# A change to a kernel

A Trainium2 kernel in Tile. Each change is traced through the code before it is run; then its result is given, and at the end why.

## The reference

~~~python
import numpy as np
import jax
import jax.numpy as jnp
def _softmax(x, axis=-1):
    return jax.nn.softmax(x, axis=axis)
def _gelu(x):
    return jax.nn.gelu(x, approximate=True)
def _silu(x):
    return jax.nn.silu(x)
def _sigmoid(x):
    return jax.nn.sigmoid(x)
def _layernorm(x, axis=-1, eps=1e-05):
    m = jnp.mean(x, axis=axis, keepdims=True)
    v = jnp.var(x, axis=axis, keepdims=True)
    return (x - m) / jnp.sqrt(v + eps)
def _scatter_add(tgt, idx, src, axis=0):
    return tgt.at[idx].add(src)
def _segment_sum(src, seg, n):
    return jax.ops.segment_sum(src, seg, n)
kernel_name = 'mk_seq_preln_d1_jaxref_r4_f66671'
def setup_inputs(seed: int=0):
    np.random.seed(seed)
    _w = jnp.asarray
    def _L0_attn_setup():
        import jax, jax.numpy as jnp
        import numpy as np
        import math
        N_HEAD = 16
        N_EMBD = 256
        HEAD_D = N_EMBD // N_HEAD
        BASE = 2500
        def rope(Y):
            d = Y.shape[-1]
            t = Y.shape[-2]
            theta = BASE ** (-2.0 * jnp.arange(d // 2, dtype=Y.dtype) / d)
            theta2 = jnp.concatenate([theta, theta], axis=0)
            pos = jnp.arange(1, t + 1, dtype=Y.dtype)
            C = pos[:, None] * theta2[None, :]
            cos, sin = (jnp.cos(C), jnp.sin(C))
            Y2 = jnp.concatenate([-Y[..., d // 2:], Y[..., :d // 2]], axis=-1)
            return Y * cos + Y2 * sin
        key = jax.random.key(seed)
        ks = jax.random.split(key, 9)
        s = 0.02
        x = jax.random.normal(ks[0], (4, 512, N_EMBD), dtype=jnp.float32)
        Wq = jax.random.normal(ks[1], (N_EMBD, N_EMBD), dtype=jnp.float32) * s
        bq = jnp.zeros((N_EMBD,), dtype=jnp.float32)
        Wk = jax.random.normal(ks[2], (N_EMBD, N_EMBD), dtype=jnp.float32) * s
        bk = jnp.zeros((N_EMBD,), dtype=jnp.float32)
        Wv = jax.random.normal(ks[3], (N_EMBD, N_EMBD), dtype=jnp.float32) * s
        bv = jnp.zeros((N_EMBD,), dtype=jnp.float32)
        Wo = jax.random.normal(ks[4], (N_EMBD, N_EMBD), dtype=jnp.float32) * s
        bo = jnp.zeros((N_EMBD,), dtype=jnp.float32)
        return {'x': x, 'Wq': Wq, 'bq': bq, 'Wk': Wk, 'bk': bk, 'Wv': Wv, 'bv': bv, 'Wo': Wo, 'bo': bo}
    _L0_attn_in = _L0_attn_setup()
    def _L0_ffn_setup():
        import jax, jax.numpy as jnp
        import numpy as np
        BLOCK = 16
        _GRID = jnp.array([0.0, 0.5, 1.0, 1.5, 2.0, 3.0, 4.0, 6.0], dtype=jnp.float32)
        _MID = jnp.array([0.25, 0.75, 1.25, 1.75, 2.5, 3.5, 5.0], dtype=jnp.float32)
        def fp4_quant_dequant(x):
            shape = x.shape
            xb = x.reshape(shape[:-1] + (shape[-1] // BLOCK, BLOCK))
            scale = jnp.max(jnp.abs(xb), axis=-1, keepdims=True) / 6.0
            scale = jnp.maximum(scale, jnp.float32(1e-12))
            xn = xb / scale
            idx = jnp.searchsorted(_MID, jnp.abs(xn))
            q = _GRID[idx] * jnp.sign(xn) * scale
            return q.reshape(shape)
        def fp4_linear(x, w):
            xq = fp4_quant_dequant(x)
            wq = fp4_quant_dequant(w)
            return jnp.einsum('bsk,nk->bsn', xq, wq)
        key = jax.random.key(seed)
        k1, k2, k3, k4 = jax.random.split(key, 4)
        H, I = (256, 704)
        x = jax.random.normal(k1, (4, 1024, H), dtype=jnp.float32)
        w_gate = jax.random.normal(k2, (I, H), dtype=jnp.float32) * 0.02
        w_up = jax.random.normal(k3, (I, H), dtype=jnp.float32) * 0.02
        w_down = jax.random.normal(k4, (H, I), dtype=jnp.float32) * 0.02
        return {'x': x, 'w_gate': w_gate, 'w_up': w_up, 'w_down': w_down}
    _L0_ffn_in = _L0_ffn_setup()
    _d = {'L0_attn_x': _L0_attn_in['x'], 'L0_attn_Wq': _L0_attn_in['Wq'], 'L0_attn_bq': _L0_attn_in['bq'], 'L0_attn_Wk': _L0_attn_in['Wk'], 'L0_attn_bk': _L0_attn_in['bk'], 'L0_attn_Wv': _L0_attn_in['Wv'], 'L0_attn_bv': _L0_attn_in['bv'], 'L0_attn_Wo': _L0_attn_in['Wo'], 'L0_attn_bo': _L0_attn_in['bo'], 'L0_ffn_w_gate': _L0_ffn_in['w_gate'], 'L0_ffn_w_up': _L0_ffn_in['w_up'], 'L0_ffn_w_down': _L0_ffn_in['w_down']}
    _x0 = _d['L0_attn_x']
    _d['L0_attn_x'] = jax.random.normal(jax.random.fold_in(jax.random.key(seed), 1), (2, 2048, 256), dtype=_x0.dtype)
    del _x0
    return _d
def reference(L0_attn_x, L0_attn_Wq, L0_attn_bq, L0_attn_Wk, L0_attn_bk, L0_attn_Wv, L0_attn_bv, L0_attn_Wo, L0_attn_bo, L0_ffn_w_gate, L0_ffn_w_up, L0_ffn_w_down):
    def _L0_attn_ref(x, Wq, bq, Wk, bk, Wv, bv, Wo, bo):
        import jax, jax.numpy as jnp
        import numpy as np
        import math
        N_HEAD = 16
        N_EMBD = 256
        HEAD_D = N_EMBD // N_HEAD
        BASE = 2500
        def rope(Y):
            d = Y.shape[-1]
            t = Y.shape[-2]
            theta = BASE ** (-2.0 * jnp.arange(d // 2, dtype=Y.dtype) / d)
            theta2 = jnp.concatenate([theta, theta], axis=0)
            pos = jnp.arange(1, t + 1, dtype=Y.dtype)
            C = pos[:, None] * theta2[None, :]
            cos, sin = (jnp.cos(C), jnp.sin(C))
            Y2 = jnp.concatenate([-Y[..., d // 2:], Y[..., :d // 2]], axis=-1)
            return Y * cos + Y2 * sin
        b, t, _ = x.shape
        def split_heads(y):
            return y.reshape(b, t, N_HEAD, HEAD_D).transpose(0, 2, 1, 3)
        q = split_heads(x @ Wq.T + bq)
        k = split_heads(x @ Wk.T + bk)
        v = split_heads(x @ Wv.T + bv)
        q, k = (rope(q), rope(k))
        scale = math.sqrt(HEAD_D)
        att = jnp.einsum('bhqd,bhkd->bhqk', q, k) / scale
        mask = jnp.tril(jnp.ones((t, t), dtype=bool))
        att = jnp.where(mask, att, -jnp.inf)
        att = jax.nn.softmax(att, axis=-1)
        y = jnp.einsum('bhqk,bhkd->bhqd', att, v)
        y = y.transpose(0, 2, 1, 3).reshape(b, t, N_EMBD)
        return y @ Wo.T + bo
    def _L0_ffn_ref(x, w_gate, w_up, w_down):
        import jax, jax.numpy as jnp
        import numpy as np
        BLOCK = 16
        _GRID = jnp.array([0.0, 0.5, 1.0, 1.5, 2.0, 3.0, 4.0, 6.0], dtype=jnp.float32)
        _MID = jnp.array([0.25, 0.75, 1.25, 1.75, 2.5, 3.5, 5.0], dtype=jnp.float32)
        def fp4_quant_dequant(x):
            shape = x.shape
            xb = x.reshape(shape[:-1] + (shape[-1] // BLOCK, BLOCK))
            scale = jnp.max(jnp.abs(xb), axis=-1, keepdims=True) / 6.0
            scale = jnp.maximum(scale, jnp.float32(1e-12))
            xn = xb / scale
            idx = jnp.searchsorted(_MID, jnp.abs(xn))
            q = _GRID[idx] * jnp.sign(xn) * scale
            return q.reshape(shape)
        def fp4_linear(x, w):
            xq = fp4_quant_dequant(x)
            wq = fp4_quant_dequant(w)
            return jnp.einsum('bsk,nk->bsn', xq, wq)
        gate = fp4_linear(x, w_gate)
        y = fp4_linear(x, w_up)
        h = jax.nn.silu(gate) * y
        return fp4_linear(h, w_down)
    x = L0_attn_x
    x = x + _L0_attn_ref(_layernorm(x, axis=-1), L0_attn_Wq, L0_attn_bq, L0_attn_Wk, L0_attn_bk, L0_attn_Wv, L0_attn_bv, L0_attn_Wo, L0_attn_bo)
    x = x + _L0_ffn_ref(_layernorm(x, axis=-1), L0_ffn_w_gate, L0_ffn_w_up, L0_ffn_w_down)
    return x
_drawn_inputs = setup_inputs
def setup_inputs(seed=0):
    import zlib
    import numpy as np
    out = dict(_drawn_inputs(seed))
    spreads = {'L0_attn_bq': (0.0, 0.8),
     'L0_attn_bk': (0.0, 0.8),
     'L0_attn_bv': (0.0, 0.3),
     'L0_attn_bo': (0.0, 0.1)}
    factors = {'L0_attn_Wq': 8.0, 'L0_attn_Wk': 8.0, 'L0_attn_Wv': 8.0}
    for name, (base, spread) in spreads.items():
        noise = np.random.default_rng([zlib.crc32(name.encode()), seed]).standard_normal(out[name].shape)
        drawn = base * np.exp(spread * noise) if base else spread * noise
        out[name] = jnp.asarray(drawn.astype(out[name].dtype))
    for name, factor in factors.items():
        out[name] = (out[name] * factor).astype(out[name].dtype)
    return out
~~~

## The kernel

This version passes the check below. Parts that the changes do not touch are left out, as marked.

~~~python
from contextlib import ExitStack
import concourse.bass as bass
import concourse.tile as tile
from concourse import mybir
# ... lines 5 to 11 stand in the diff
ALU = mybir.AluOpType
AX = mybir.AxisListType
PSUM = bass.MemoryType.PSUM
# ... lines 15 to 25 stand in the diff
NEG = -1.0e30
# ... lines 27 to 32 stand in the diff
    mybir.EngineType.Activation,
    mybir.EngineType.Pool,
)
# ... lines 36 to 53 stand in the diff
    tc: tile.TileContext,
    x: bass.AP,
    wq: bass.AP,
    bq: bass.AP,
    wk: bass.AP,
    bk: bass.AP,
    wv: bass.AP,
    bv: bass.AP,
    wo: bass.AP,
    bo: bass.AP,
    w_gate: bass.AP,
    w_up: bass.AP,
    w_down: bass.AP,
    rope: bass.AP,
    out: bass.AP,
):
    nc = tc.nc
    B, T, E = x.shape
    I = w_gate.shape[0]
    NT = T // P
    NC = T // CH
    KE = E // P
# ... lines 76 to 90 stand in the diff
    ps_a = ctx.enter_context(tc.tile_pool(name="ps_a", bufs=1, space=PSUM))
    ps_m = ctx.enter_context(tc.tile_pool(name="ps_m", bufs=1, space=PSUM))
# ... lines 93 to 101 stand in the diff
                in_=part,
# ... lines 103 to 134 stand in the diff
        nc.scalar.dma_start(
            brows[i * NBLK : (i + 1) * NBLK], vec.rearrange("(n o) -> n o", n=NBLK)
        )
    bvb = const.tile([P, E], F32, name="bvb")
    bob = const.tile([P, E], F32, name="bob")
    nc.scalar.dma_start(bvb, bv.partition_broadcast(P))
    nc.scalar.dma_start(bob, bo.partition_broadcast(P))
# ... lines 142 to 150 stand in the diff
    wgT = const.tile([P, KE, I], F32, name="wgT")
    wuT = const.tile([P, KE, I], F32, name="wuT")
    wdT = const.tile([P, KI, E], F32, name="wdT")
    def small(cols, name):
        return ps_m.tile([P, CH], F32, tag="pm", name=name)[:, :cols]
    last = {}
    seen = 0
    def in_order():
        nonlocal seen
        made = nc.cur_bb.bb.instructions
        new = []
        for ins in reversed(made):
            if len(new) == len(made) - seen:
                break
            new.append(ins)
        for ins in reversed(new):
            if ins.engine not in ORDERED:
                continue
            if ins.engine in last:
                tc.add_manual_dep(
                    ins,
                    last[ins.engine],
                    mybir.DependencyInfo(
                        mybir.DependencyClass.NoSync, mybir.DependencyReason.DATA
                    ),
                    reason="order of tracing",
                )
            last[ins.engine] = ins.name
        seen = len(made)
    def deviation(pool, src):
# ... lines 181 to 184 left out
        nc.vector.bn_stats(stats, src)
        nc.vector.bn_aggr(mv, stats)
        nc.gpsimd.tensor_scalar(ve, mv[:, 1:2], LN_EPS, 1.0, ALU.add, ALU.mult)
        nc.gpsimd.tensor_tensor(rstd, ve, minus_half, ALU.pow)
        return mv, rstd
    def normed(dst, src, mv, rstd):
        nc.vector.tensor_scalar(dst, src, mv[:, 0:1], rstd, ALU.subtract, ALU.mult)
    def fp4(src, engine=nc.gpsimd, step_of=None):
        r, n = src.shape
        nb = n // BLOCK
        def blocks(t):
            return t.rearrange("p (n k) -> p n k", k=BLOCK)
        def spread(t):
            return t.unsqueeze(2).to_broadcast([r, nb, BLOCK])
        scale = ffn.tile([P, nb], F32, tag=f"scale{n}", name="scale")[:r]
        def scaled():
            inv = ffn.tile([P, nb], F32, tag=f"inv{n}", name="inv")[:r]
            nc.vector.tensor_reduce(
                scale, blocks(src), AX.X, ALU.max, apply_absolute_value=True
            )
            nc.vector.tensor_scalar(scale, scale, 1.0 / 6.0, 1e-12, ALU.mult, ALU.max)
            nc.vector.reciprocal(inv, scale)
            nc.gpsimd.tensor_scalar(inv, inv, NUDGE, 1.0, ALU.mult, ALU.mult)
            engine.tensor_tensor(blocks(src), blocks(src), spread(inv), ALU.mult)
        def rounded():
            if step_of:
                step = step_of("step")[:r, :n]
            else:
                step = ffn.tile([P, I], F32, tag="step", name="step", bufs=1)[:r, :n]
            nc.vector.tensor_scalar(
                step.bitcast(I32), src.bitcast(I32), EXPONENT, None, ALU.bitwise_and
            )
            nc.vector.tensor_scalar(step, step, 1.0, MAGIC, ALU.max, ALU.mult)
            engine.tensor_tensor(src, src, step, ALU.add)
# ... lines 219 to 226 stand in the diff
        pt = small(KE * E, "ptw").rearrange("p (k r o) -> p k r o", k=KE, r=KE)
        for k in range(KE):
            for r in range(KE):
                nc.tensor.transpose(pt[:, k, r, :], raw[:, r, k * P : (k + 1) * P], ident)
        put(pt.rearrange("p k r o -> p k (r o)"))
    def load_rounded(w, row, rows, col, cols, put):
        st = {}
        def load():
            raw = ffn.tile([P, E], F32, tag="xn", name="wr", bufs=2)[:rows, :cols]
            nc.sync.dma_start(raw, w[row : row + rows, col : col + cols])
            st["raw"] = raw
            st["scaled"], st["rounded"] = fp4(raw)
        def turn():
            pt = small(KE * P, "ptr").rearrange("p (k o) -> p k o", k=KE)
            for k in range(0, cols, P):
                n = min(P, cols - k)
                nc.tensor.transpose(
                    pt[:n, k // P, :rows], st["raw"][:, k : k + n], ident[:rows, :rows]
                )
            put(pt)
        return [
            (0, load),
            (3, lambda: st["scaled"]()),
            (2, lambda: st["rounded"]()),
            (4, turn),
        ]
    def weight_items():
        items = []
        for w, wT in ((w_gate, wgT), (w_up, wuT)):
            for row in range(0, I, P):
                rows = min(P, I - row)
                def put(pt, wT=wT, row=row, rows=rows):
                    nc.scalar.copy(wT[:, :, row : row + rows], pt[:, :, :rows])
                items.append(load_rounded(w, row, rows, 0, E, put))
        for row in range(0, E, P):
            for col in range(0, I, E):
                cols = min(E, I - col)
                def put(pt, row=row, col=col, cols=cols):
                    for k in range(0, cols, P):
                        n = min(P, cols - k)
                        nc.scalar.copy(
                            wdT[:n, (col + k) // P, row : row + P], pt[:n, k // P, :]
# ... lines 269 to 275 stand in the diff
            t = c * TPC + i
            if i == 0:
                xnTs[b, c] = pre.tile([P, KE, CH], F32, tag="xnT", name="xnT")
            st[i] = pre.tile([P, E], F32, tag="xn", name="xin", bufs=3)
            nc.sync.dma_start(st[i], x[b, t * P : (t + 1) * P, :])
        def spread(i):
            st[i] = st[i], *deviation(pre, st[i])
        def norm(i):
            st[i], *by = st[i]
            normed(st[i], st[i], *by)
        def turn(i):
            pt = small(KE * P, "ptx").rearrange("p (k o) -> p k o", k=KE)
            for k in range(KE):
                nc.tensor.transpose(pt[:, k, :], st[i][:, k * P : (k + 1) * P], ident)
            nc.scalar.copy(xnTs[b, c][:, :, i * P : (i + 1) * P], pt)
        steps = []
        for i in range(TPC + 3):
            for what, lag in ((turn, 3), (norm, 2), (spread, 1), (load, 0)):
                if 0 <= i - lag < TPC:
                    steps.append((1, lambda what=what, at=i - lag: what(at)))
        return steps
    def project_steps(b, c, blk):
        cols = slice(blk * P, (blk + 1) * P)
        st = {}
# ... lines 300 to 305 stand in the diff
                rope[:, c * 2 * CH : (c + 1) * 2 * CH],
            )
# ... lines 308 to 316 stand in the diff
                    lhsT=wqkT[:, k, i, cols],
                    rhs=xnT[:, k, :],
# ... lines 319 to 370 stand in the diff
                for k in range(KE):
                    nc.tensor.matmul(
                        pv[:, i, :],
                        lhsT=xnTs[b, c][:, k, i * P : (i + 1) * P],
                        rhs=wvT[:, k, cols],
                        start=(k == 0),
                        stop=(k == KE - 1),
                    )
            nc.vector.tensor_tensor(
                vs[c, blk][:, : TPC * HEADS * AUG].rearrange(
                    "p (i h e) -> p i h e", i=TPC, e=AUG
                )[:, :, :, 1:],
                pv.rearrange("p i (h e) -> p i h e", e=HD),
                bvb[:, cols]
                .rearrange("p (h e) -> p h e", e=HD)
                .unsqueeze(1)
                .to_broadcast([P, TPC, HEADS, HD]),
                ALU.add,
            )
        return [
            (0, begin),
            (4, lambda: product(0)),
            (1.5, lambda: turned(0)),
            (4.5, lambda: laid_out(0)),
            (4, lambda: product(1)),
            (1.5, lambda: turned(1)),
# ... lines 397 to 478 stand in the diff
            jj = (j % TPC) * P
# ... lines 480 to 501 stand in the diff
                st["av"] = ps_a.tile([P, CH], F32, tag="av", name="av")
            v = vs[j // TPC, g // 2]
            off = offset(j)
            for d in range(2):
                for h in range(2):
# ... lines 507 to 514 stand in the diff
                    )
        def close():
            st["avs"] = att.tile([P, CH], F32, tag="avs", name="avs", bufs=1)
            nc.scalar.copy(st["avs"], st["av"])
        def divide():
            pt = small(CH, "pty").rearrange("p (i s d) -> p i s d", i=TPC, s=GROUP)
            for i in range(TPC):
                nc.tensor.transpose(
                    pt[:, i].rearrange("p s d -> p (s d)"),
                    st["avs"][:, i * P : (i + 1) * P],
                    ident,
                )
            den = att.tile([P, TPC, GROUP, 1], F32, tag="den", name="den")
            nc.vector.reciprocal(den, pt[:, :, :, 0:1])
            if g == 0:
                rows[b, c] = att.tile([P, TPC, E], F32, tag="y", name="y")
            wide = GROUP * HD
            nc.vector.tensor_tensor(
                rows[b, c][:, :, g * wide : (g + 1) * wide].rearrange(
                    "p i (s d) -> p i s d", d=HD
                ),
                pt[:, :, :, 1:AUG],
                den.to_broadcast([P, TPC, GROUP, HD]),
                ALU.mult,
# ... lines 539 to 550 stand in the diff
        for k0 in range(0, n, CH):
            pt = small(CH, "pth").rearrange("p (k o) -> p k o", o=P)
            full = min(TPC, (n - k0) // P)
            rest = min(CH, n - k0) - full * P
            for k in range(full + (rest > 0)):
                m = P if k < full else rest
                at = k0 + k * P
                nc.tensor.transpose(pt[:m, k, :], src[:, at : at + m], ident)
            k1 = k0 // P
            nc.scalar.copy(dst[:, k1 : k1 + full, :], pt[:, :full, :])
            if rest:
                nc.scalar.copy(dst[:rest, k1 + full, :], pt[:rest, full, :])
    def ffn_steps(b, c, i, last=False):
        st = {}
        t = c * TPC + i
        own = None
        def token(slot, tag, bufs):
            nonlocal own
# ... lines 569 to 575 stand in the diff
                return ffn.tile([P, KI * P], F32, tag=tag, name=tag, bufs=1)
            return exps.tile([P, 2 * CH], F32, tag="ex", name=tag)[:, : KI * P]
        def load():
            st["x0"] = token(0, "x0", 1)
            nc.sync.dma_start(st["x0"], x[b, t * P : (t + 1) * P, :])
        def turn_attended():
            nc.gpsimd.tensor_tensor(st["x0"], st["x0"], bob, ALU.add)
            st["yT"] = token(1, "xT", 2).rearrange("p (k o) -> p k o", k=KE)
            transposed(rows[b, c][:, i, :], st["yT"])
        def attended():
            po = small(E, "po")
            for k in range(KE):
                nc.tensor.matmul(
                    po,
                    lhsT=st["yT"][:, k, :],
                    rhs=woT[:, k, :],
                    start=(k == 0),
                    stop=(k == KE - 1),
                )
            st["x1"] = token(2, "x1", 2)
            nc.vector.tensor_tensor(st["x1"], po, st["x0"], ALU.add)
            st["by"] = deviation(ffn, st["x1"])
        def scaled():
            st["xn"] = token(3, "xn", 2)
            normed(st["xn"], st["x1"], *st["by"])
            first, st["rounded"] = fp4(
                st["xn"], step_of=(lambda _: token(0, "x0", 1)) if last else None
            )
            first()
        def turn_normed():
            st["xrT"] = token(1, "xT", 2).rearrange("p (k o) -> p k o", k=KE)
            transposed(st["xn"], st["xrT"])
        def gated(wT, what):
            pg = ps_s.tile([P, 2, CH], F32, tag="ps", name="pg")
            for half in range(2):
                for k in range(KE):
                    nc.tensor.matmul(
                        pg[:, half, :IH],
                        lhsT=st["xrT"][:, k, :],
                        rhs=wT[:, k, half * IH : (half + 1) * IH],
                        start=(k == 0),
                        stop=(k == KE - 1),
                    )
            if what == "gate":
                st["h"] = wide("h")[:, :I].rearrange("p (a n) -> p a n", a=2)
                nc.scalar.activation(st["h"], pg[:, :, :IH], AF.Tanh, scale=0.5)
                nc.vector.scalar_tensor_tensor(
                    st["h"], st["h"], 1.0, pg[:, :, :IH], ALU.add, ALU.mult
                )
            else:
                nc.vector.scalar_tensor_tensor(
                    st["h"], pg[:, :, :IH], 0.5, st["h"], ALU.mult, ALU.mult
# ... lines 628 to 634 left out
        def turn_gated():
            st["hrT"] = wide("hrT").rearrange("p (k o) -> p k o", k=KI)
            transposed(st["hf"][:, :CH], st["hrT"])
        def turn_rest():
            transposed(st["hf"][:, CH:], st["hrT"][:, TPC:, :])
        def down():
            po = small(E, "pd")
# ... lines 642 to 650 left out
            nc.vector.tensor_tensor(st["x1"], po, st["x1"], ALU.add)
# ... lines 652 to 654 left out
            (3, turn_attended),
            (1.5, attended),
            (3, scaled),
            (2, lambda: st["rounded"]()),
            (4, turn_normed),
            (1.5, lambda: gated(wgT, "gate")),
            (2, lambda: gated(wuT, "up")),
            (2, scaled_gated),
            (3, lambda: st["rounded"]()),
            (6, turn_gated),
            (1, turn_rest),
            (1.5, down),
        ]
    order = [(b, c) for b in range(B) for c in range(NC)]
    slots = NG * len(order)
    def run(steps):
        for step in steps:
            step()
            in_order()
    def placed(steps, lo, hi):
        lags = [lag for lag, _ in steps]
        lags[0] = 0
        at, out = 0, []
        for lag, step in zip(lags, (step for _, step in steps)):
# ... lines 679 to 684 stand in the diff
        if n:
# ... lines 686 to 703 stand in the diff
            divides.append(divide)
# ... lines 705 to 711 stand in the diff
        k, blk = divmod(m, NBLK)
        at, use = place[2 * m - 2], place[2 * m]
        lo = max(done, at + 0.3 * (place[2 * m - 1] - at))
        hi = use - 0.5
        if blk == 0:
            side += placed(norm_steps(*order[k]), done, lo)
        steps = project_steps(*order[k], blk)
        if order[k][1] == 0 and k:
            free = (place[2 * m - 1] + place[2 * m]) / 2
            side += placed(steps[:6], lo, free - 0.1)
            side += placed(steps[6:], free, free + 0.2)
        else:
            side += placed(steps, lo, hi)
        done = hi
    items = weight_items()
    share = 8.0 / (len(items) + 1)
    for i, steps in enumerate(items):
        side += placed(steps, i * share, (i + 1.9) * share)
    raw_o = []
    side.append((0.2, lambda: raw_o.append(load_plain(wo, "y", att))))
# ... lines 732 to 738 stand in the diff
    for k in range(len(order) - 1):
        lo = max(at, ready[k])
        last_k = NC - 1 if k < NC - 1 else len(order) - 1
        until = ready[last_k] if k < NC - 1 else end
        at = lo + (until - lo) / (last_k - k)
        if NG * k + 10 < slots:
            at = min(at, lo + (place[NG * k + 10] - lo) / 0.85)
        share = (at - lo) / TPC
        for i in range(TPC):
            side += placed(
                ffn_steps(*order[k], i), lo + i * share, lo + (i + 1.25) * share
# ... lines 750 to 759 stand in the diff
    pt = small(2 * NBLK, "ptb")
    nc.tensor.transpose(pt, brows, ident[: 2 * NBLK, : 2 * NBLK])
    nc.scalar.copy(bqk.rearrange("p a b -> p (a b)"), pt)
    run(rest[3:])
    transpose_plain(raw_k, lambda pt: nc.scalar.copy(wqkT[:, :, 1, :], pt))
    run([steps[1]])
    transpose_plain(raw_v, lambda pt: nc.scalar.copy(wvT, pt))
    run(steps[2:])
    run(step for _, step in sorted(main + side, key=lambda at: at[0]))
    tail = []
    at = [0, 0, 1.5, 5.5, 8, 11, 12, 14.5, 17.3, 20, 26.7, 27.2, 28.2]
    for i in range(TPC):
        for n, (_, step) in enumerate(ffn_steps(*order[-1], i, True)):
            tail.append((at[n] + i * (3.5 if n < 6 else 9.5), step))
    run(step for _, step in sorted(tail, key=lambda at: at[0]))
def rope_table(t):
    import numpy as np
    half = HD // 2
    theta = np.float32(ROPE_BASE) ** (
        np.float32(-2.0) * np.arange(half, dtype=np.float32) / np.float32(HD)
    )
    theta = np.concatenate([theta, theta]).astype(np.float32)
    angle = np.arange(1, t + 1, dtype=np.float32)[:, None] * theta[None, :]
    sign = np.where(np.arange(HD) < half, -1.0, 1.0).astype(np.float32)
    both = np.stack([np.cos(angle), np.sin(angle) * sign], axis=1).astype(np.float32)
    both = both.reshape(t // CH, CH, 2, HD).transpose(3, 0, 2, 1).reshape(HD, -1)
    return np.ascontiguousarray(np.tile(both, (P // HD, 1)))
# ... lines 787 to 800 left out
def kernel(**inputs):
# ... lines 802 to 811 left out
    for name, a in given.items():
        arrays[f"in_{name}_dram"] = a
        args.append(
# ... lines 815 to 818 left out
    args.append(
# ... lines 820 to 825 left out
~~~

## The check

Each version is built for the chip and then run in the instruction-level simulator with its race detector on. The run must end, and the outputs must be finite and agree with the reference within bounds. A version can fail by a data race, a semaphore race, a deadlock, NaN or inf, wrong values, a read of memory that it has not written, or a refusal by the build. The simulator fills memory that was never written with NaN and refuses most reads of bytes that still belong to an earlier tile. Tile gives a tile its slot at its first write; tiles of one tag take their slots in the order in which the code first writes them, while other ready work may be reordered; a deadlock over slots is found when the kernel is built. The race detector takes semaphore waits and drains, with what follows from them, as order. Queue order serves between TensorE's matmuls and transposes, except in the row-tile case below; on another engine it does not order a compute instruction's write after an earlier compute instruction's read, whatever the distance. It also counts as data races, when nothing orders them, two engines on one PSUM bank and 32-partition quadrant, reads included; two matmuls from different row tiles of one tiling mode into one bank and quadrant; and two Pool instructions in which different Q7 cores both read or both write the same 16 partitions, the cores being counted from each operand's start partition. A wait on an engine's compute instruction covers its earlier compute instructions. Most reads of SBUF or PSUM bytes last written under another tensor's name are refused, padding included.

## Change 1, to the kernel above

~~~diff
--- before.py
+++ after.py
@@ -5,7 +5,6 @@
 from concourse._compat import with_exitstack
 from concourse.masks import make_identity
 F32 = mybir.dt.float32
-F32R = mybir.dt.float32r
 BF16 = mybir.dt.bfloat16
 I32 = mybir.dt.int32
 AF = mybir.ActivationFunctionType
@@ -15,11 +14,10 @@
 P = 128
 N_HEAD = 16
 HD = 16
-SLOT = 32
-STRIP = 64
+STRIP = 32
+PARTS = 128 // STRIP
 GROUP = 4
 NG = N_HEAD // GROUP
-NDUO = N_HEAD // 2
 AUG = HD + 1
 ROPE_BASE = 2500
 LN_EPS = 1e-5
@@ -27,6 +25,7 @@
 CH = 512
 TPC = CH // P
 BLOCK = 16
+QRING = 6
 ORDERED = (
     mybir.EngineType.PE,
     mybir.EngineType.DVE,
@@ -36,18 +35,6 @@
 MAGIC = 1.5 * 2.0**22
 EXPONENT = 0x7F800000
 NUDGE = 1.0 - 1.5 * 2.0**-23
-def merged(*lists):
-    lists = [x for x in lists if x]
-    done = [0] * len(lists)
-    out = []
-    while any(d < len(x) for d, x in zip(done, lists)):
-        i = min(
-            (i for i in range(len(lists)) if done[i] < len(lists[i])),
-            key=lambda i: (done[i] + 0.5) / len(lists[i]),
-        )
-        out.append(lists[i][done[i]])
-        done[i] += 1
-    return out
 @with_exitstack
 def layer_kernel(
     ctx: ExitStack,
@@ -76,15 +63,10 @@
     KI = -(-I // P)
     IH = I // 2
     NBLK = E // P
-    DUOS = NDUO // NBLK
     HEADS = N_HEAD // NBLK
     const = ctx.enter_context(tc.tile_pool(name="const", bufs=1))
-    qry = ctx.enter_context(tc.tile_pool(name="qry", bufs=5))
-    spill = ctx.enter_context(
-        tc.tile_pool(name="spill", bufs=4, space=bass.MemoryType.DRAM)
-    )
     att = ctx.enter_context(tc.tile_pool(name="att", bufs=2))
-    exps = ctx.enter_context(tc.tile_pool(name="exps", bufs=4))
+    exps = ctx.enter_context(tc.tile_pool(name="exps", bufs=6))
     pre = ctx.enter_context(tc.tile_pool(name="pre", bufs=1))
     ffn = ctx.enter_context(tc.tile_pool(name="ffn", bufs=2))
     ps_s = ctx.enter_context(tc.tile_pool(name="ps_s", bufs=3, space=PSUM))
@@ -93,9 +75,9 @@
     ident = const.tile([P, P], F32, name="ident")
     make_identity(nc, ident)
     def triangle(name, sign):
-        full = pre.tile([P, 2, P], F32, tag="xnT", name="tri")
+        full = pre.tile([P, PARTS, P], F32, tag="xnT", name="tri")
         nc.gpsimd.memset(full, 0.0)
-        for strip in range(2):
+        for strip in range(PARTS):
             part = full[strip * STRIP : (strip + 1) * STRIP]
             nc.gpsimd.affine_select(
                 out=part,
@@ -103,32 +85,30 @@
                 compare_op=ALU.is_ge,
                 fill=NEG,
                 base=0,
-                pattern=[[-sign * STRIP, 2], [sign, P]],
+                pattern=[[-sign * STRIP, PARTS], [sign, P]],
                 channel_multiplier=-sign,
             )
-        t = const.tile([P, 2, P], BF16, name=name)
+        t = const.tile([P, PARTS, P], BF16, name=name)
         nc.vector.tensor_copy(t, full)
         return t
     mask_q = triangle("mask_q", 1)
     mask_k = triangle("mask_k", -1)
     pick = const.tile([P, STRIP], BF16, name="pick")
-    for strip in range(2):
+    for strip in range(PARTS):
         rows = slice(strip * STRIP, (strip + 1) * STRIP)
         nc.vector.tensor_copy(pick[rows], ident[rows, rows])
-    less = []
-    for d in range(2):
-        flat = pre.tile([P, P], F32, tag="cs", name="flat")
-        nc.gpsimd.memset(flat, 0.0)
-        for h in range(2):
-            r = STRIP * h + SLOT * d
-            nc.gpsimd.memset(flat[r : r + SLOT], -1.0)
-        t = const.tile([P, P], F32R, name=f"less{d}")
-        nc.vector.tensor_copy(t, flat)
-        less.append(t)
     minus_half = const.tile([P, 1], F32, name="minus_half")
     nc.gpsimd.memset(minus_half, -0.5)
-    mslots = const.tile([P, TPC, GROUP, SLOT], F32, name="mslots")
-    nc.gpsimd.memset(mslots, 0.0)
+    mslots = []
+    for n in range(2):
+        t = const.tile([P, TPC, GROUP, STRIP], F32, name=f"mslots{n}")
+        nc.gpsimd.memset(t, 0.0)
+        mslots.append(t)
+    qring = []
+    for n in range(QRING):
+        t = const.tile([P, CH], F32, name=f"qT{n}")
+        nc.gpsimd.memset(t, 0.0)
+        qring.append(t)
     bqk = const.tile([P, 2, NBLK], F32, name="bqk")
     brows = pre.tile([2 * NBLK, P], F32, tag="xn", name="brows", bufs=3)
     for i, vec in enumerate((bq, bk)):
@@ -142,9 +122,10 @@
     kTs, vs = {}, {}
     for c in range(NC):
         for blk in range(NBLK):
-            kTs[c, blk] = const.tile([P, DUOS, CH], F32R, name=f"kT{c}_{blk}")
             v = const.tile([P, TPC * HEADS * AUG + HD], F32, name=f"v{c}_{blk}")
             vs[c, blk] = v
+        for g in range(NG):
+            kTs[c, g] = const.tile([P, CH], F32, name=f"kT{c}_{g}")
     wqkT = const.tile([P, KE, 2, E], F32, name="wqkT")
     wvT = const.tile([P, KE, E], F32, name="wvT")
     woT = const.tile([P, KE, E], F32, name="woT")
@@ -219,8 +200,8 @@
             engine.tensor_tensor(src, src, step, ALU.subtract)
             engine.tensor_tensor(blocks(src), blocks(src), spread(scale), ALU.mult)
         return scaled, rounded
-    def load_plain(w, tag, pool=pre):
-        raw = pool.tile([P, KE, E], F32, tag=tag, name="wraw")
+    def load_plain(w, tag, pool=pre, bufs=None):
+        raw = pool.tile([P, KE, E], F32, tag=tag, name="wraw", bufs=bufs)
         nc.sync.dma_start(raw, w.rearrange("(r p) i -> p r i", p=P))
         return raw
     def transpose_plain(raw, put):
@@ -269,7 +250,8 @@
                         )
                 items.append(load_rounded(w_down, row, P, col, cols, put))
         return items
-    xnTs, qTs = {}, {}
+    xnTs, qTs, maxima = {}, {}, {}
+    groups = [(b, c, g) for b in range(B) for c in range(NC) for g in range(NG)]
     def norm_steps(b, c):
         st = {}
         def load(i):
@@ -300,6 +282,8 @@
         def begin():
             if b == 0:
                 nc.gpsimd.memset(vs[c, blk], 1.0)
+                for g in range(2 * blk, 2 * blk + 2):
+                    nc.gpsimd.memset(kTs[c, g], -1.0)
             st["cs"] = pre.tile([P, 2, CH], F32, tag="cs", name="cs")
             nc.sync.dma_start(
                 st["cs"].rearrange("p s q -> p (s q)"),
@@ -308,9 +292,7 @@
         def product(i):
             xnT = xnTs[b, c]
             pj = ps_s.tile([P, 2, CH], F32, tag="ps", name="pj")[:, 0, :]
-            qb = pre.tile([P, CH], F32, tag="high", name="qb")
-            t1 = pre.tile([P, CH], F32, tag="t1", name="t1")
-            t2 = pre.tile([P, CH], F32R, tag="t2", name="t2")
+            qb = pre.tile([P, CH], F32, tag="qb", name="qb")
             for k in range(KE):
                 nc.tensor.matmul(
                     pj,
@@ -319,52 +301,28 @@
                     start=(k == 0),
                     stop=(k == KE - 1),
                 )
-            bias = bqk[:, i, blk : blk + 1]
-            nc.scalar.activation(qb, pj, AF.Identity, bias=bias)
-            nc.vector.scalar_tensor_tensor(
-                t1, pj, bias, st["cs"][:, 0, :], ALU.add, ALU.mult
-            )
-            st["turned"] = qb, t1, t2
+            nc.scalar.activation(qb, pj, AF.Identity, bias=bqk[:, i, blk : blk + 1])
+            st["qb"] = qb
         def turned(i):
-            qb, t1, t2 = st["turned"]
-            swapped = t2.bitcast(F32)
-            nc.vector.stream_shuffle(swapped, qb, [n ^ (HD // 2) for n in range(32)])
-            nc.gpsimd.tensor_tensor(swapped, swapped, st["cs"][:, 1, :], ALU.mult)
-            nc.gpsimd.tensor_tensor(t1, t1, swapped, ALU.add)
+            t1 = pre.tile([P, CH], F32, tag="t1", name="t1", bufs=2)
+            t2 = pre.tile([P, CH], F32, tag="t2", name="t2")
+            nc.vector.stream_shuffle(t2, st["qb"], [n ^ (HD // 2) for n in range(32)])
+            nc.gpsimd.tensor_tensor(t1, st["qb"], st["cs"][:, 0, :], ALU.mult)
+            nc.gpsimd.tensor_tensor(t2, t2, st["cs"][:, 1, :], ALU.mult)
+            nc.gpsimd.tensor_tensor(t1, t1, t2, ALU.add)
+            st["turned"] = t1
         def laid_out(i):
-            _, t1, t2 = st["turned"]
-            high = pre.tile([P, CH], F32R, tag="high", name="high")
-            nc.scalar.copy(high, t1)
-            nc.gpsimd.tensor_tensor(t2, t1, high.bitcast(F32), ALU.subtract)
-            parts = spill.tile([DUOS, 2, 2, HD, CH], F32, tag="parts", name="parts")
-            for part, src in enumerate((high, t2)):
-                nc.sync.dma_start(
-                    parts[:, :, part].rearrange("d h e q -> (d h) e q"), src.bitcast(F32)
-                )
-            per = DUOS // 2
-            if i == 0:
-                for half in range(2):
-                    qTs[b, c, 2 * blk + half] = qry.tile(
-                        [P, per, CH], F32R, tag="qT", name="qT"
+            for g in range(2 * blk, 2 * blk + 2):
+                if i == 0:
+                    n = groups.index((b, c, g))
+                    assert n < QRING or groups[n - QRING] in maxima
+                    qTs[b, c, g] = qring[n % QRING]
+                dst = kTs[c, g] if i else qTs[b, c, g]
+                for s in range(GROUP):
+                    at = HD * (GROUP * (g % 2) + s)
+                    nc.sync.dma_start(
+                        dst[STRIP * s : STRIP * s + HD], st["turned"][at : at + HD]
                     )
-            for h in range(2):
-                for half in range(2):
-                    at = STRIP * h + SLOT * half
-                    if i == 0:
-                        for pair in range(2):
-                            nc.sync.dma_start(
-                                qTs[b, c, 2 * blk + pair][at : at + SLOT].bitcast(F32),
-                                parts[per * pair : per * (pair + 1), h].rearrange(
-                                    "d s e q -> (s e) d q"
-                                ),
-                            )
-                    else:
-                        src = parts[:, h, half].rearrange("d e q -> e d q")
-                        for twice in range(2):
-                            to = at + HD * twice
-                            nc.sync.dma_start(
-                                kTs[c, blk][to : to + HD].bitcast(F32), src
-                            )
         def values():
             pv = small(CH, "pv").rearrange("p (i o) -> p i o", i=TPC)
             for i in range(TPC):
@@ -397,82 +355,84 @@
             (4.5, lambda: laid_out(1)),
             (1, values),
         ]
-    def strips(t, h, *rest):
-        return t[(slice(STRIP * h, STRIP * (h + 1)), *rest)]
-    def masked(sc, h, col, mask):
-        for half in range(2):
-            at = STRIP * half
-            nc.tensor.matmul(
-                sc[:, h, col + at : col + at + STRIP],
-                lhsT=strips(mask, h, half),
-                rhs=strips(pick, h),
-                start=False,
-                stop=(half == 1),
-            )
-    maxima = {}
+    def strip(t, s, rows, *rest):
+        return t[(slice(STRIP * s, STRIP * s + rows), *rest)]
+    def masked(sc, d, col, mask):
+        for u in range(PARTS):
+            at = col + STRIP * u
+            for h in range(2):
+                nc.tensor.matmul(
+                    sc[:, h, at : at + STRIP],
+                    lhsT=strip(mask, 2 * d + h, STRIP, u),
+                    rhs=strip(pick, 2 * d + h, STRIP),
+                    start=False,
+                    stop=(u == PARTS - 1),
+                )
+    half_used = 1
+    def half_of(pair):
+        nonlocal half_used
+        half_used = pair.pop(pair.index(1 - half_used) if 1 - half_used in pair else 0)
+        return half_used
     def max_steps(b, c, g):
         steps = []
         st = {}
-        def one(i, kc, d):
+        slots = mslots[g % 2]
+        def one(i, kc, pair):
             qT = qTs[b, c, g]
-            kT = kTs[kc, g // 2]
-            if "mx" not in st:
-                st["mx"] = att.tile([P, TPC, 2, 2], F32, tag="mx", name="mx")
-            if (kc, d) == (0, 0) and c:
-                st["parts"] = att.tile([P, 2, 2, NC], F32, tag="parts", name="parts", bufs=3)
-            duo = 2 * (g % 2) + d
+            kT = kTs[kc, g]
+            if kc == 0 and len(pair) == 2 and c:
+                st["parts"] = att.tile([P, GROUP, NC], F32, tag="parts", name="parts", bufs=3)
+            d = half_of(pair)
+            heads = slice(2 * d, 2 * d + 2)
             cols = CH if kc < c else (i + 1) * P
             sc = ps_s.tile([P, 2, CH], F32, tag="ps", name="sc")
             for h in range(2):
                 nc.tensor.matmul(
                     sc[:, h, :cols],
-                    lhsT=strips(qT, h, d, slice(i * P, (i + 1) * P)),
-                    rhs=strips(kT, h, duo, slice(0, cols)),
+                    lhsT=strip(qT, 2 * d + h, HD, slice(i * P, (i + 1) * P)),
+                    rhs=strip(kT, 2 * d + h, HD, slice(0, cols)),
                     start=True,
                     stop=(kc < c),
                 )
             if kc == c:
-                for h in range(2):
-                    masked(sc, h, cols - P, mask_q)
-            dst = st["mx"][:, i, :, d : d + 1] if c == 0 else st["parts"][:, :, d, kc : kc + 1]
+                masked(sc, d, cols - P, mask_q)
+            dst = st["parts"][:, heads, kc] if c else slots[:, i, heads, HD]
             nc.vector.tensor_reduce(dst, sc[:, :, :cols], AX.X, ALU.max)
-            if c and (kc, d) == (c, 1):
+            if c and kc == c and not pair:
                 nc.vector.tensor_reduce(
-                    st["mx"][:, i].rearrange("p h d -> p (h d)"),
-                    st["parts"][:, :, :, : c + 1].rearrange("p h d k -> p (h d) k"),
-                    AX.X,
-                    ALU.max,
-                )
-        def split():
-            mx = st["mx"].rearrange("p i h d -> p i (h d)")
-            nc.vector.tensor_copy(mslots[:, :, :, 0].bitcast(F32R), mx)
-            nc.vector.tensor_tensor(mslots[:, :, :, 1], mx, mslots[:, :, :, 0], ALU.subtract)
+                    slots[:, i, :, HD], st["parts"][:, :, : c + 1], AX.X, ALU.max
+                )
         def turn():
-            pt = small(CH, "ptm").rearrange("p (i q) -> p i q", i=TPC)
+            pt = small(CH, "ptm")
+            nc.tensor.matmul(pt, lhsT=ident, rhs=qTs[b, c, g], start=True, stop=False)
             for i in range(TPC):
-                nc.tensor.transpose(
-                    pt[:, i, :], mslots[:, i].rearrange("p s d -> p (s d)"), ident
-                )
-            mT = att.tile([P, CH], F32R, tag="mT", name="mT")
-            nc.scalar.copy(mT, pt.rearrange("p i q -> p (i q)"))
-            maxima[b, c, g] = mT
+                nc.tensor.matmul(
+                    pt[:, i * P : (i + 1) * P],
+                    lhsT=slots[:, i].rearrange("p s d -> p (s d)"),
+                    rhs=ident,
+                    start=False,
+                    stop=(i == TPC - 1),
+                )
+            qm = att.tile([P, CH], F32, tag="qm", name="qm", bufs=3)
+            nc.scalar.copy(qm, pt)
+            maxima[b, c, g] = qm
         for i in range(TPC):
             for kc in range(c + 1):
-                for d in range(2):
-                    steps.append(lambda i=i, kc=kc, d=d: one(i, kc, d))
-        return steps, split, turn
+                pair = [0, 1]
+                for _ in range(2):
+                    steps.append(lambda i=i, kc=kc, pair=pair: one(i, kc, pair))
+        return steps, turn
     rows = {}
     def value_steps(b, c, g):
         nk = TPC * (c + 1)
         st = {}
         def offset(j):
             return max(0, j - TPC * c) * P
-        def score(j, d):
-            qT = qTs[b, c, g]
-            kT = kTs[j // TPC, g // 2]
-            mT = maxima[b, c, g]
+        def score(j, pair):
+            kT = kTs[j // TPC, g]
+            qm = maxima[b, c, g]
+            d = half_of(pair)
             off = offset(j)
-            duo = 2 * (g % 2) + d
             sc = ps_s.tile([P, 2, CH], F32, tag="ps", name="sx")
             ex = exps.tile([P, 2, CH], F32, tag="ex", name="ex")
             st[j, d] = ex
@@ -480,22 +440,13 @@
             for h in range(2):
                 nc.tensor.matmul(
                     sc[:, h, off:],
-                    lhsT=strips(kT, h, duo, slice(jj, jj + P)),
-                    rhs=strips(qT, h, d, slice(off, CH)),
+                    lhsT=strip(kT, 2 * d + h, AUG, slice(jj, jj + P)),
+                    rhs=strip(qm, 2 * d + h, AUG, slice(off, CH)),
                     start=True,
-                    stop=False,
-                )
-            for h in range(2):
-                nc.tensor.matmul(
-                    sc[:, h, off:],
-                    lhsT=strips(less[d], h),
-                    rhs=strips(mT, h, slice(off, CH)),
-                    start=False,
                     stop=(j < TPC * c),
                 )
             if j >= TPC * c:
-                for h in range(2):
-                    masked(sc, h, off, mask_k)
+                masked(sc, d, off, mask_k)
             nc.scalar.activation(ex[:, :, off:], sc[:, :, off:], AF.Exp, scale=HD**-0.5)
         def weigh(j):
             if j == 0:
@@ -507,8 +458,8 @@
                     s = 2 * d + h
                     at = ((j % TPC) * HEADS + GROUP * (g % 2) + s) * AUG
                     nc.tensor.matmul(
-                        st["av"][SLOT * s : SLOT * (s + 1), off:],
-                        lhsT=v[:, at : at + SLOT],
+                        st["av"][STRIP * s : STRIP * (s + 1), off:],
+                        lhsT=v[:, at : at + STRIP],
                         rhs=st[j, d][:, h, off:],
                         start=(j == 0),
                         stop=(j == nk - 1),
@@ -539,12 +490,13 @@
             )
         steps = []
         for j in range(nk):
-            for d in range(2):
-                steps.append(lambda j=j, d=d: score(j, d))
+            pair = [0, 1]
+            for _ in range(2):
+                steps.append((True, lambda j=j, pair=pair: score(j, pair)))
             if j:
-                steps.append(lambda j=j: weigh(j - 1))
-        steps.append(lambda: weigh(nk - 1))
-        steps.append(close)
+                steps.append((False, lambda j=j: weigh(j - 1)))
+        steps.append((False, lambda: weigh(nk - 1)))
+        steps.append((False, close))
         return steps, divide
     def transposed(src, dst):
         n = src.shape[1]
@@ -569,7 +521,7 @@
             if not last:
                 return ffn.tile([P, E], F32, tag=tag, name=tag, bufs=bufs)
             if own is None:
-                own = qry.tile([P, TPC, E], F32, tag="qT", name="own")
+                own = att.tile([P, TPC, E], F32, tag="own", name="own", bufs=TPC)
             return own[:, slot, :]
         def wide(tag):
             if not last:
@@ -679,6 +631,20 @@
             at += lag
             out.append((lo + (hi - lo) * at / max(sum(lags), 1), step))
         return out
+    def woven(ms, vs):
+        ms = list(ms)
+        count = sum(score for score, _ in vs)
+        total, seen, out = len(ms), 0, []
+        for score, step in vs:
+            if not score:
+                out.append([step])
+                continue
+            seen += 1
+            n = len(ms) - (total - round(total * seen / count))
+            out.append([step] + ms[:n])
+            ms = ms[n:]
+        out += [ms[n : n + 2] for n in range(0, len(ms), 2)]
+        return [lambda fs=fs: [f() for f in fs] for fs in out]
     place = [0]
     for n in range(slots + 1):
         cost = 0.4 * (order[n // NG][1] + 1) if n < slots else 0
@@ -686,18 +652,18 @@
             cost += 0.6 * (order[(n - 1) // NG][1] + 1)
         place.append(place[-1] + cost)
     main = []
-    left, before, behind, divides = [], [], [], []
+    left, before, behind, divides, divided = [], [], [], [], []
     for n in range(slots + 1):
-        now, end = [], []
+        now = []
         if n < slots:
-            now, split, turn = max_steps(*order[n // NG], n % NG)
-            end = [split]
-        lead = merged(now[:4], behind)
+            now, turn = max_steps(*order[n // NG], n % NG)
         late = 8 if n < slots else 0
         values = before[: len(before) - late]
+        steps = woven(now[:4], behind) + left
         behind = before[len(before) - late :]
-        steps = lead + left + divides[n - 2 : n - 1] * (n > 1)
-        steps += merged(now[4:], values) + end
+        rest = woven(now[4:], values)
+        rest[3:3] = divides[n - 2 : n - 1] * (n > 1)
+        steps += rest
         if n < slots:
             left = [turn]
             before, divide = value_steps(*order[n // NG], n % NG)
@@ -705,7 +671,10 @@
         else:
             steps.append(divides[-1])
         lo, hi = place[n : n + 2]
-        main += [(lo + (hi - lo) * i / len(steps), step) for i, step in enumerate(steps)]
+        for i, step in enumerate(steps):
+            main.append((lo + (hi - lo) * i / len(steps), step))
+            if step in divides:
+                divided.append(main[-1][0])
     side = []
     done = 0.1
     for m in range(1, NBLK * len(order)):
@@ -732,7 +701,7 @@
     side.append(
         (1.0, lambda: transpose_plain(raw_o[0], lambda pt: nc.scalar.copy(woT, pt)))
     )
-    ready = [(place[NG * k + NG + 1] + place[NG * k + NG + 2]) / 2 for k in range(len(order) - 1)]
+    ready = [divided[NG * k + NG - 1] + 0.01 for k in range(len(order) - 1)]
     ready[0] = max(ready[0], 8.2)
     end = place[slots]
     at = 0
@@ -750,10 +719,10 @@
             )
     rest = [step for _, step in norm_steps(*order[0])]
     run([rest[0]])
-    raw_q = load_plain(wq, "t1")
+    raw_q = load_plain(wq, "t1", bufs=2)
     run(rest[1:3])
     steps = [step for _, step in project_steps(*order[0], 0)]
-    raw_k = load_plain(wk, "high")
+    raw_k = load_plain(wk, "qb")
     run([steps[0]])
     raw_v = load_plain(wv, "t2")
     transpose_plain(raw_q, lambda pt: nc.scalar.copy(wqkT[:, :, 0, :], pt))
~~~

### Trace

1. The diff, hunk by hunk.
- Constants: `F32R`, `SLOT`, `NDUO`, `DUOS`, `merged` go; `STRIP = 32`, `PARTS = 4`, `QRING = 6`.
- Pools: `qry` and `spill` go; `exps` 4 to 6 bufs.
- Masks become [128,4,128], `pick` four strips; `less` goes; two `mslots`, six `qring` const tiles, zeroed.
- `kTs[c, g]`: 16 F32 tiles [128,512], memset -1 in `begin` at b == 0.
- `product`/`turned`: tags `qb`, `t1` (bufs 2), `t2`; the DVE read of `pj` goes.
- `laid_out`: SBUF-to-SBUF DMAs of 16 partitions.
- `masked`, `one`, `score`: 32-row tiles, `half_of`; `turn` adds q and maxima in `pm`, copies to `qm`.
- `own` moves to `att`, bufs 4; `woven`, `divided`, `ready`, start-up tags change.

2. Does SBUF fit? KiB per partition, with E=256, I=704, KI=6, NC=4.
- const: ident 0.5, masks 2, pick 0.06, mslots 4, qring 12, bvb/bob 2, vs 8×2240 B = 17.5, kT 16×2 = 32, wqkT 4, wvT 2, woT 2, wgT/wuT 11, wdT 6: about 95.
- att: qm 6, avs 2, y 8, own 16, small tiles under 1: about 33. exps 24.
- pre: xnT 4, xn 3, cs 4, qb 2, t1 4, t2 2: 19. ffn: step 2.75, xn 2, x0 1, xT 2, x1 2, h 3, hrT 3, small about 1: 17.
- Total about 188 of about 208. It fits with 20 to spare.

3. Masks. `value = -sign*p' - sign*32*u + sign*j`. For `mask_q`, with lhsT[k, m] against the identity strip, out[m, 32u+n] is 0 when m ≥ n+32u, so query ≥ key. For `mask_k` it is n+32u ≥ m, again query ≥ key. `p'` counts from the slice start, as `base=0` already required with 64-row strips. `affine_select` starts at 0, 32, 64, 96, quadrant starts. The Pool memset of `full` and the selects use different core counts; they overlap on the tile, so Tile draws waits. The DVE copies into `pick` have input and output on one strip.

4. Rope. `qb` is written by ACT, read by DVE shuffle and Pool; t1 = qb·cos, t2 = shuffled·signed sin. `raw_k` holds tag `qb` (1 slot) until `transpose_plain(raw_k)`, which is traced before `run([steps[1]])`. `raw_v` holds `t2` until its transpose, traced before `turned(0)` in `steps[2:]`. `raw_q` passes `bufs=2`, matching `t1`. No slot cycle forms.

5. Layout. For blk=1, g=3, s=2: at = 16·6 = 96, local head 6, head 14 = 4·3+2, destination rows 64..79. Correct. A DMA source at partition 16 is an AP start on dim 0, legal for DMA. Rows 32s+16..31 of `kT` stay -1, those of `qring` stay 0. The memset precedes the DMAs on the same tile, so a WAW wait is drawn.

6. The ring assert. Steady slot costs: place = 0, 0.4, 1.4, 2.4, 3.4, 4.8, 6.8, 8.8, 10.8, 13.2... `laid_out(0)` is at lag 10 of 21 in [lo, hi]. It writes groups 2m, 2m+1, needing `turn` of 2m-5, traced early in slot 2m-4. For m=3: lo = max(done 2.9, 3.4+0.42) = 3.82, and `turn` of group 1 is near 1.4 to 2.4. In general lo ≥ place[2m-2], which is past slot 2m-4. The assert holds, and all readers of the old q (`one`, `turn`) are traced before the overwrite. `score` reads `qm`, not the ring.

7. `kT` overwrite at b=1. For m=8 (c=0, blk 0), `laid_out(1)` is `steps[6]`, placed from `free`, mid slot 15. Group 13's scores are traced in slot 14, with the last 8 steps at the head of slot 15. Those 8 read j = 14, 15, so kc=3; the kc=0 reads ended in slot 14. For m=9, groups 14, 15: group 15's values run in slot 16, overwrite mid slot 17. For c=1, m=10: lo ≥ place[18], after every `kT` read of b=0. Reads come first in each case.

8. Arithmetic of the new scores. `one` contracts 16 rows of strip 2d+h. The maximum goes to `slots[:, i, s, 16]`. `turn`: ident·qT with `start=True` writes the whole bank and sets all bits; four accumulating matmuls add slotsᵀ, putting the maximum in row 32s+16, where q is 0. `score` contracts 17 rows: q·k − max. Other slot columns are zero from the memset. `mslots[g % 2]` is rewritten in slot n+2, after `turn` at the head of slot n+1. For c=3, i=3: `parts[:, heads, kc]` filled for kc 0..3, both d; `not pair` is true on the second call only, after both are written.

9. PSUM accumulation in `masked`. Bank h gets one `start=True` matmul over [off:], then four 32-column adds where the bits are set. Within one `sc` tile bank h is written only from row tile 2d+h: score and mask use the same strip. The two h run in different banks. `stop` is set on one column range only; the check's treatment of that resembles the old `half == 1` form, and the Trainium skill (PSUM — Partial Sum Buffer) states `last_mm` has no effect.

10. Row tiles across slot reuse: can two row tiles write one bank unordered? `ps_s` has 3 slots, so a later tile reuses tile k's banks, and with `half_of` choosing d it can be a different row tile. Tile k is released after its reader (DVE reduce or ACT Exp), which waited on tile k's last matmul. The first matmul of the later tile waits on that release, and the second follows in the other bank, also read by that same reader. The semaphore chain PE → reader → PE orders them. Each `sc` has one reader engine; `pj` now has ACT only.

11. `half_of` with pair [0,1]: first call pops 1−half_used; in `woven` a max step may intervene; the second call pops the remaining element either by index or by 0. Both d are always covered, so `st[j, d]` exists for `weigh`.

12. Slots. `qm` bufs 3: written at slot n+1, last read at the head of n+2, where `behind` precedes `left`; ample. `ex`: at most four live before `weigh(j-1)`. `av` (1 slot): `close` of group n-2 is in `behind`, before the next `weigh(0)`. `avs` (1 slot): `divide` n-2 at `rest[3:3]` follows its `close` and precedes the next, in slot n+1. For n=16: late=0, `behind` closes 14, divide 14, values 15, divide 15. `y` bufs 2: divide of group 4k+8 is in slot 4k+10; the last `turn_attended` sits near lo+0.75..0.8·(at−lo), under the 0.85 cap at place[4k+10]. `woven` with c=0: 4 max steps and an empty or short `vs` falls to the pair loop; no zero division, since `count` is used only on a score. `own` has 4 slots for 4 tail tiles.

13. Weighing. No fault is shown. The riskiest new access is a 32-row matmul into a reused `ps_s` bank from another strip; it is closed by the release after `tensor_reduce(dst, sc...)` or the Exp activation. Residual risk lies in builder checks on fp32 matmuls at tile row 96 with 17 rows, where the Trainium skill does not say more than that starts 0/32/64/96 are allowed. The version is expected to pass.

Verdict before the run: it passes the check (chance of passing: 66 in 100).

### Result

The version passed the check.

## Why change 1 passed

A near version gave wrong values:

~~~text
output 0 (2, 2048, 256): relative error 6.308e-02 (under 2e-2 is asked for); farthest at (0, 1543, 75): 1.0997624397277832 for -0.793181836605072
~~~

From that version to this one:

~~~diff
--- before.py
+++ after.py
@@ -653,5 +653,5 @@
         place.append(place[-1] + cost)
     main = []
-    left, before, behind, divides = [], [], [], []
+    left, before, behind, divides, divided = [], [], [], [], []
     for n in range(slots + 1):
         now = []
@@ -672,5 +672,8 @@
             steps.append(divides[-1])
         lo, hi = place[n : n + 2]
-        main += [(lo + (hi - lo) * i / len(steps), step) for i, step in enumerate(steps)]
+        for i, step in enumerate(steps):
+            main.append((lo + (hi - lo) * i / len(steps), step))
+            if step in divides:
+                divided.append(main[-1][0])
     side = []
     done = 0.1
@@ -699,5 +702,5 @@
         (1.0, lambda: transpose_plain(raw_o[0], lambda pt: nc.scalar.copy(woT, pt)))
     )
-    ready = [(place[NG * k + NG + 1] + place[NG * k + NG + 2]) / 2 for k in range(len(order) - 1)]
+    ready = [divided[NG * k + NG - 1] + 0.01 for k in range(len(order) - 1)]
     ready[0] = max(ready[0], 8.2)
     end = place[slots]
~~~

The weak point is the traced order of `divide`, which writes `rows[b, c]`, and `turn_attended`, which reads it. The rule comes from the code: `run` traces steps by sorted position, so a read traced early depends on no later write.

`woven` packs several steps into one. In slot 17 (place 40.4 to 41.4) there are 8 + 1 + 6 = 15 steps. The divide of group 15 has index 12, so it lands at 41.2.

The near version kept `ready` at the slot's midpoint, 40.9. With a share of about 1.74 and lag 3 of 30.5, `turn_attended` for i = 0 lands near 41.11. This takes the left-out first entry to be `load`. It reads columns 192 to 255 of `rows[0, 3]` before they are written, which spoils tokens 1536 to 1663 of batch 0. The message's (0, 1543, 75) lies there, and `woT` spreads the error to column 75. The stale bytes are likely an earlier `y`; the message does not say why the read was not refused.

The original kernel had this divide at 13 of 24, or 40.94, ahead of the read. In the near version the slots that hold the last divide of the other chunks that `ready` covers (5, 9, 13, 21, 25, 29) give at most 12/27, before the midpoint.

`ready = [divided[NG * k + NG - 1] + 0.01 ...]` starts each chunk's FFN after its last divide, here at 41.21. The chip: not run.

The trace in hindsight. The pass was forecast without testing the line that secures it. Step 1 lists `divided` and `ready`; step 12 checks only the reuse of the `y` slots, not that `divide` precedes `turn_attended`. Steps 6, 7, 8 and 10 close other real risks, and the space sum of 188 KiB recounts.

Step 12 is false in "For n=16: late=0, `behind` closes 14". `slots` is 4·8 = 32, so late is 0 at n = 32, with groups 30 and 31. At n = 16 late is 8. Step 12 is also false in saying that a short `vs` falls to the pair loop: the last score of `vs` takes all remaining max steps, so the pair loop gets steps only when `vs` holds no score.

Steps 9 and 13 left the check's behaviour open. The result settles that the check accepts 17-row fp32 matmuls at row 96 and `stop` on one column range.

To carry over. When a change regroups or moves steps in a schedule sorted by position, recompute the producer's position against each consumer's start in the slot with the fewest steps. Check whether the start is derived from the producer's position or from a fixed fraction of the slot.
